# A change to a kernel

A Trainium2 kernel in raw Bass. Each change is traced through the code before it is run; then its result is given, and at the end why.

## The inputs

From the reference program:

~~~python
kernel_name = 'mk_decoder_preln_d1_seqx_r4_067e12'
~~~

The reference program's inputs, by name, type and shape:

~~~text
x: float32 [1, 2048, 256]
ctx_768: float32 [1, 1601, 192]
L0_attn_in_proj_w: float32 [1024, 256]
L0_attn_conv_w: float32 [512, 4]
L0_attn_conv_b: float32 [512]
L0_attn_x_proj_w: float32 [48, 512]
L0_attn_dt_proj_w: float32 [512, 16]
L0_attn_dt_proj_b: float32 [512]
L0_attn_A_log: float32 [512, 16]
L0_attn_D: float32 [512]
L0_attn_out_proj_w: float32 [256, 512]
L0_attn_norm_w: float32 [256]
L0_attn_ffn_w1: float32 [1024, 256]
L0_attn_ffn_b1: float32 [1024]
L0_attn_ffn_w2: float32 [256, 1024]
L0_attn_ffn_b2: float32 [256]
L0_attn_ffn_norm_w: float32 [256]
L0_xattn_Wq: float32 [256, 256]
L0_xattn_bq: float32 [256]
L0_xattn_Wk: float32 [192, 256]
L0_xattn_bk: float32 [256]
L0_xattn_Wv: float32 [192, 256]
L0_xattn_bv: float32 [256]
L0_xattn_Wo: float32 [256, 256]
L0_xattn_bo: float32 [256]
L0_ffn_norm_gamma: float32 [256]
L0_ffn_slot_norm_gamma: float32 [256]
L0_ffn_slot_embeds: float32 [8, 128, 256]
L0_ffn_w1: float32 [8, 256, 1024]
L0_ffn_b1: float32 [8, 1024]
L0_ffn_w2: float32 [8, 1024, 256]
L0_ffn_b2: float32 [8, 256]
~~~

## The kernel

This version passes the check below. Parts that the changes do not touch are left out, as marked.

~~~python
from contextlib import ExitStack
import concourse.bass as bass
from concourse import mybir
F32 = mybir.dt.float32
BF16 = mybir.dt.bfloat16
ALU = mybir.AluOpType
ACT = mybir.ActivationFunctionType
AX = mybir.AxisListType.X
P = 128
T = 2048
DM = 256
DK = DM // P
DI = 512
DB = DI // P
# ... lines 15 to 17 left out
FH = 1024
FB = FH // P
NH, HD = 16, 16
KV = 1601
KB = -(-KV // P)
# ... lines 23 to 26 left out
C = 512
NC = T // C
CT = C // P
TT = T // P
EARLY_LATE = [(0, TT - CT), (TT - CT, TT)]
# ... lines 32 to 45 left out
DP = DB // 2
# ... lines 47 to 53 left out
TERMS = [(0, 0), (0, 1), (1, 0), (1, 1), (0, 2), (2, 0)]
XR = len(TERMS) * HD
KCOLS = [(o, min(512, KV - o)) for o in range(0, KV, 512)]
KSENT = DK * len(TERMS)
# ... lines 58 to 66 stand in the diff
    return sum(len(m) for m in K_MARKS[:j]) + K_MARKS[j].index(what) + K_MARKS[j].count(what)
def q_count(c, what, k=DK - 1):
    marks = Q_MARKS[c]
    return sum(len(m) for m in Q_MARKS[:c]) + marks.index(what) + (k + 1 if marks.count(what) > 1 else 1)
CH = {}
_at = 0
for _n, _w in (("conv_w", DB * TAPS), ("conv_b", DB), ("dt_b", DB), ("a_log", DB * NS), ("skip", DB),
               ("ffn_b1", FB), ("bq", DK), ("bk", DK), ("moe_b1", NE * FB)):
# ... lines 75 to 77 left out
def decoder_layer(nc, x_d, ctx_d, win_d, xproj_d, dtw_d, wout_d, w1_d, w2_d, wq_d, wk_d, wv_d, wo_d,
                  chan_d, scales_d, rows_d, slots_d, mw1_d, mw2_d, mb2_d, out_d, bc_scratch, kx_d, qx_d, vx_d):
    with ExitStack() as ctx:
# ... lines 81 to 139 left out
        vx = a.take(KB, NH, 2 * HD)
# ... lines 141 to 158 left out
        gate = m.take(FB, C)
# ... lines 160 to 162 left out
        w2 = m.take(FB, DM)
# ... lines 164 to 198 left out
        kf = Stack(hsum_at).take(DK, 512)
        ksq = Stack(h1_at).take(DK, 512)
# ... lines 201 to 211 left out
        xat = [xat_loop, xat_loop, xat_tail, xat_tail]
        qf_loop = Stack(a0t_at).take(DK, C)
        qf = [qf_loop, qf_loop, Stack(zs_at).take(DK, C), Stack(zs_at + DB * C).take(DK, C)]
# ... lines 215 to 245 left out
        hid = e2.take(2, FB, P)
# ... lines 247 to 257 left out
        for n in range(NW):
            e4 = Stack(at_slots if n == 0 else at_lg + (n - 1) * (DK * FH + FB * DM))
            mw.append((e4.take(DK, FH), e4.take(FB, DM)))
        e5 = Stack(at_slots + NE * DM)
        junk4 = e5.take(NE, DM)
        S = {name: sem(name) for name in """
            x_first w_first w_mamba consts prep_act prep_dve mamba_done
st1 ve1 rs1 a0_ready a0t_ps a0t_ready z_ps u_ps u_raw z_ready hist_in conv_step u_ready
            xdbl_ps xdbl_ready bc_stored b_even b_odd c_even c_odd dt_ps head_ready sp_in sp_act sp_step delta_ready
            du_ready da_ready dbu_ready scan_done carry_done hc_ready pair_ready y_acc skip_done
            yz_ready op_ps hsum_ready ss1 ms1 rms1 h1_ready h1t_ps h1t_ready ff1_ps g_ready ff2_ps
            r_ready ss2 ms2 rms2 rn_ready x1_ready
            w_attn w_out w_ffn row_out k_ps k_act kr_ready kx_out kx_in v_ps vx_ready vx_out vx_init
            st2  ve3 rs3 xa_ready xat_ps q_act q_ps qr_ready qp_done qx_out qx_in
# ... lines 272 to 308 left out
        def _(sp):
# ... lines 310 to 325 left out
            def store_keys(j, n):
                o, w = KCOLS[j]
                sp.wait_ge(S["k_act"], k_count(j, "kp%d" % n))
                for r, (_, b) in enumerate(TERMS):
                    if b == n:
                        for k in range(DK):
                            sp.dma_start(kx_d[HD * r:HD * r + HD, HALF * k:HALF * k + HALF, o:o + w],
                                         kp[n][:, k, 0:w]).then_inc(S["kx_out"], 16)
            def store_values(v):
                b, nb = VPAIRS[v]
                if v and v % 2 == 0:
                    sp.wait_ge(S["vx_out"], 16 * v)
                sp.wait_ge(S["vx_ready"], v + 1)
                sp.dma_start(vx_d[:, b:b + nb, :], vst[v % VST][:, 0:nb].rearrange("p b h d -> p b (h d)")).then_inc(S["vx_out"], 16)
            def store_queries(c, n):
                for r, (b, _) in enumerate(TERMS):
                    if b == n:
                        for k in range(DK):
                            sp.dma_start(qx_d[c, HD * r:HD * r + HD, HALF * k:HALF * k + HALF, :],
                                         qp[c][n][:, k, :]).then_inc(S["qx_out"], 16)
            def load_queries(c):
                sp.wait_ge(S["qx_out"], 16 * KSENT * (c + 1))
                landed = S["qx_in"] if c else S["kx_in"]
                sp.dma_start(qx[0:XR, c], qx_d[c, 0:XR, :, :]).then_inc(landed, 16)
                sp.dma_start(qx[XR:XR + 1, c], qx_d[c, XR:XR + 1, :, :]).then_inc(landed, 16)
            def load_ffn():
                sp.wait_ge(S["vx_out"], 16 * len(VPAIRS))
                sp.wait_ge(S["kx_out"], 16 * KSENT * len(KCOLS))
                sp.wait_ge(S["row_out"], 16 * (NC + 1))
                sp.dma_start(wout, wout_d).then_inc(S["w_out"], 16)
# ... lines 356 to 393 stand in the diff
                c, n = q // NS, q % HP * BG
                sp.dma_start(flat(bg[:, q % 2]), bc_scratch[c:c + 1, n:n + BG, :].rearrange("o n t -> o (n t)").to_broadcast([P, BG * C])).then_inc(b_in[q % 2], 16)
            def load_c(q):
                if q >= 2:
# ... lines 398 to 405 left out
            for c in range(NC):
                sp.wait_ge(S["bc_stored"], c * 16 + 16)
                for i in range(NS):
                    load_b(c * NS + i)
                    if c or i:
                        load_c(c * NS + i - 1)
                    if i == 10 and c + 1 < NC:
                        store_bc(c + 1)
                    keys_and_values_out(c * NS + i)
# ... lines 415 to 420 stand in the diff
            load_queries(0)
            load_queries(1)
            sp.dma_start(wo, wo_d).then_inc(S["w_attn"], 16)
            sp.wait_ge(S["mamba_done"], ENGINES)
            sp.dma_start(se, slots_d).then_inc(S["w_slots"], 16)
            for c in range(2, NC):
                for n in range(3):
                    sp.wait_ge(S["qp_done"], 3 * (c - 2) + n + 1)
                    store_queries(c, n)
# ... lines 430 to 454 left out
        def _(pool):
# ... lines 456 to 492 left out
            def key_rest(j, n):
                pool.wait_ge(S["k_act"], k_count(j, "kp1" if n else "ksq"))
                w = KCOLS[j][1]
                pool.tensor_tensor(kf[:, :, 0:w], kf[:, :, 0:w], kp[n][:, :, 0:w], ALU.subtract).then_inc(S["kr_ready"], 1)
            def query_root(c):
                pool.wait_ge(S["ve3"], c + 1)
                rsqrt(rstd[:, c * CT:c * CT + CT], ve[:, c * CT:c * CT + CT], CT).then_inc(S["rs3"], 1)
            def query_rest(c, n):
                pool.wait_ge(S["q_act"], q_count(c, "qp1" if n else "qsq"))
                pool.tensor_tensor(flat(qf[c]), flat(qf[c]), flat(qp[c][n]), ALU.subtract).then_inc(S["qr_ready"], 1)
# ... lines 503 to 508 left out
            pool.memset(zero_row[0:NH, :], 0.0).then_inc(S["vx_init"], 1)
            layer_norm_root(0)
            for c in range(NC):
# ... lines 512 to 539 stand in the diff
            query_root(2)
            second_root(NC - 1)
            pool.wait_ge(S["rms2"], NC)
            pool.sem_inc(S["mamba_done"], 1)
            query_root(3)
# ... lines 545 to 557 left out
        def _(act):
# ... lines 559 to 583 left out
            def step_input(c, p):
                h = c * DP + p
                if h:
                    act.wait_ge(S["du_ready"], h)
                for x in range(DP):
                    d = DP * p + x
                    act.wait_ge(S["dt_ps"], h * DP + x + 1)
                    act.activation(sp_exp[:, x], work(x), ACT.Abs, bias=ch("dt_b")[:, d:d + 1]).then_inc(S["sp_act"], 1)
                    act.activation(delta[:, d], work(x), ACT.Relu, bias=ch("dt_b")[:, d:d + 1]).then_inc(S["sp_in"], 1)
# ... lines 593 to 600 left out
            def head_decays(c, p):
                h = c * DP + p
                act.wait_ge(S["delta_ready"], h + 1)
# ... lines 604 to 627 left out
            def first_squares(c):
                for i in range(CT):
                    act.wait_ge(S["hsum_ready"], c * 2 + i // 2 + 1)
# ... lines 631 to 635 left out
            def hidden(c, f0):
                for f in range(f0, f0 + 2):
                    act.wait_ge(S["ff1_ps"], c * FB + f + 1)
                    act.activation(gate[:, f], work(f), ACT.Gelu,
                                   bias=ch("ffn_b1")[:, f:f + 1]).then_inc(S["g_ready"], 1)
            def second_squares(c):
                for i in range(CT):
                    act.wait_ge(S["r_ready"], c * 2 + i // 2 + 1)
                    act.activation(junk[:, i], h1[:, i], ACT.Square, accum_out=sq3[:, i:i + 1]).then_inc(S["ss2"], 1)
# ... lines 645 to 651 stand in the diff
                for k in range(DK):
                    act.wait_ge(S["k_ps"], DK * j + k + 1)
                    if k and j == len(KCOLS) - 1:
                        act.wait_ge(S["v_ps"], len(VPAIRS))
                    act.activation(kf[:, k, 0:w], work(k)[:, 0:w], ACT.Identity, bias=ch("bk")[:, k:k + 1]).then_inc(S["k_act"], 1)
                act.wait_ge(S["k_act"], k_count(j, "kf"))
                act.activation(kp[0][:, :, 0:w], kf[:, :, 0:w], ACT.Copy).then_inc(S["k_act"], 1)
                act.activation(ksq[:, :, 0:w], kf[:, :, 0:w], ACT.Square).then_inc(S["k_act"], 1)
            def key_part(j, n):
                w = KCOLS[j][1]
                act.wait_ge(S["kr_ready"], 2 * j + n)
                act.activation(kp[n][:, :, 0:w], kf[:, :, 0:w], ACT.Copy).then_inc(S["k_act"], 1)
            def key_lengths(j):
                w = -(-KCOLS[j][1] // P) * NH
                act.wait_ge(S["kn_ps"], j + 1)
                act.activation(n_all[:, j * 4 * NH:j * 4 * NH + w], ps[:, 7, 0:w], ACT.Copy).then_inc(S["k_act"], 1)
            def values(v):
                b, nb = VPAIRS[v]
# ... lines 670 to 672 left out
                if v >= VST:
                    act.wait_ge(S["vx_out"], 32 * ((v - VST) // 2 + 1))
# ... lines 675 to 680 left out
            def turned_query(c):
                if c:
                    act.wait_ge(S["q_act"], q_count(c - 1, Q_MARKS[c - 1][-1]))
                for k in range(DK):
                    act.wait_ge(S["xat_ps"], c * DK + k + 1)
                    act.activation(xat[c][:, k], query_bank(c, 2, k), ACT.Copy).then_inc(S["q_act"], 1)
            def query_parts(c):
                if c < 2:
                    act.wait_ge(S["skip_done"], (NC - 1) * DP)
                    act.wait_ge(S["du_ready"], (NC - 1) * DP)
                if c == 1:
                    act.wait_ge(S["qx_out"], 16 * KSENT)
                for k in range(DK):
                    act.wait_ge(S["q_ps"], c * DK + k + 1)
                    act.activation(qf[c][:, k], query_bank(c, 4, k), ACT.Identity, bias=ch("bq")[:, k:k + 1]).then_inc(S["q_act"], 1)
                act.wait_ge(S["q_act"], q_count(c, "qf"))
                if c < 2:
                    act.activation(flat(qp[c][0]), flat(qf[c]), ACT.Copy).then_inc(S["q_act"], 1)
                act.activation(flat(xat[c]), flat(qf[c]), ACT.Square).then_inc(S["q_act"], 1)
            def query_part(c, n):
                act.wait_ge(S["qr_ready"], 2 * c + n)
                act.activation(flat(qp[c][n]), flat(qf[c]), ACT.Copy).then_inc(S["q_act"], 1)
            def query_lengths(c):
                act.wait_ge(S["qn_ps"], c + 1)
                at_col = NK + c * CT * NH
                act.activation(n_all[:, at_col:at_col + CT * NH], ps[:, 7 if c < 2 else 2, 0:CT * NH], ACT.Copy).then_inc(S["q_act"], 1)
# ... lines 707 to 715 left out
            step_input(0, 0)
# ... lines 717 to 719 left out
            decays(0)
            for c in range(NC):
                more = c + 1 < NC
# ... lines 723 to 743 stand in the diff
                            gate_input(c + 1, d)
                        for d in range(i - 14, i - 12):
# ... lines 746 to 752 stand in the diff
                    if i == 23 and more:
                        step_exp(c + 1, 0)
# ... lines 755 to 789 stand in the diff
            first_squares(NC - 1)
            turned_h1(NC - 1)
            for f in range(0, FB, 2):
                hidden(NC - 1, f)
            turned_query(2)
            second_squares(NC - 1)
            query_parts(2)
            query_lengths(2)
            act.wait_ge(S["ss2"], NC * CT)
            act.sem_inc(S["mamba_done"], 1)
            turned_query(3)
            query_parts(3)
            query_lengths(3)
# ... lines 803 to 855 left out
            for x in range(NE):
                if x >= 2:
                    act.wait_ge(S["eo_ps"], x - 1)
                for f in range(FB):
                    if f % 4 == 0:
                        act.wait_ge(S["h_ps"], 2 * x + f // 4 + 1)
                    act.activation(hid[:, x % 2, f], ps[:, 2 * (x % 2) + f // 4, tok(f % 4)], ACT.Gelu,
                                   bias=ch("moe_b1")[:, x * FB + f:x * FB + f + 1]).then_inc(S["hid_ready"], 1)
        @block.vector
        def _(dve):
# ... lines 866 to 924 left out
            def step_size(c, p):
                h = c * DP + p
                half = flat(delta[:, DP * p:DP * p + DP])
                dve.wait_ge(S["sp_in"], h * DP + DP)
                dve.wait_ge(S["sp_step"], h * 3 + 3)
                dve.tensor_tensor(half, half, flat(sp_cor), ALU.add).then_inc(S["delta_ready"], 1)
            def step_channels(c, p):
                h = c * DP + p
                dve.wait_ge(S["delta_ready"], h + 1)
# ... lines 934 to 963 left out
            def gated(c, p):
                h = c * DP + p
                dve.wait_ge(S["y_acc"], (h + 1) * HP)
                dve.wait_ge(S["z_ready"], c * DB + DP * (p + 1))
                half = flat(zs[:, c % 2, DP * p:DP * p + DP])
                dve.tensor_tensor(half, banks(0, DP), half, ALU.mult).then_inc(S["yz_ready"], 1)
            def first_residual(c, b):
                dve.wait_ge(S["op_ps"], c * 2 + b + 1)
                if c == 0 and b == 0:
                    dve.wait_ge(S["k_act"], k_count(len(KCOLS) - 1, "kp2"))
                dve.tensor_tensor(flat(hsum[:, 2 * b:2 * b + 2]), work(b), flat(a0[:, c % 3, 2 * b:2 * b + 2]),
                                  ALU.add).then_inc(S["hsum_ready"], 1)
# ... lines 976 to 991 left out
            def second_norm(c):
                dve.wait_ge(S["rms2"], c + 1)
                for i in range(CT):
                    dve.scalar_tensor_tensor(h1[:, i], h1[:, i], rstd3[:, i:i + 1], scales[:, 1, :],
                                             ALU.mult, ALU.mult).then_inc(S["rn_ready"], 1)
            def mamba_out(c):
                dve.wait_ge(S["rn_ready"], c * CT + CT)
                dve.tensor_tensor(xtile(c * CT, CT), xtile(c * CT, CT), h1, ALU.add).then_inc(S["x1_ready"], 1)
            def query_stats(c):
                dve.wait_ge(S["x1_ready"], c + 1)
                for t in range(c * CT, c * CT + CT):
                    dve.bn_stats(stat[:, t, :], xt[:, t, :]).then_inc(S["st2"], 1)
            def query_variance(c):
                t0, t1 = c * CT, c * CT + CT
                dve.wait_ge(S["st2"], 2 * t0 + CT)
                for t in range(t0, t1):
                    dve.bn_aggr(mv[:, t, :], stat[:, t, :]).then_inc(S["st2"], 1)
                dve.wait_ge(S["st2"], 2 * t1)
                dve.tensor_scalar(ve[:, t0:t1], mv[:, t0:t1, 1], 1e-5, None, ALU.add).then_inc(S["ve3"], 1)
            def normed_query(c):
                if c == 0:
                    dve.wait_ge(S["z_ready"], NC * DB)
                else:
                    dve.wait_ge(S["xat_ps"], c * DK)
                dve.wait_ge(S["rs3"], c + 1)
                for i in range(CT):
                    t = c * CT + i
                    dve.tensor_scalar(xa[c][:, i], xt[:, t, :], mv[:, t, 0:1], rstd[:, t:t + 1],
                                      ALU.subtract, ALU.mult).then_inc(S["xa_ready"], 1)
            def between(c, i):
                more = c + 1 < NC
                if c == 0:
                    if i == 1:
                        norm_stats(1)
                    if i == 2:
                        norm_moments(1)
# ... lines 1028 to 1061 stand in the diff
                        norm_stats(c + 2)
                    if i == 16:
                        norm_moments(c + 2)
# ... lines 1065 to 1081 stand in the diff
                    if i == 25:
                        step_rest(c + 1, 0)
                    if i == 26:
                        step_sum(c + 1, 0)
# ... lines 1086 to 1109 left out
            gated(NC - 1, 1)
            second_residual(NC - 2)
            second_mean(NC - 2)
            for b in range(2):
                first_residual(NC - 1, b)
            second_norm(NC - 2)
            mamba_out(NC - 2)
# ... lines 1117 to 1119 left out
            query_stats(2)
            query_variance(2)
            normed_query(2)
            dve.wait_ge(S["k_act"], k_count(len(KCOLS) - 1, "lengths"))
# ... lines 1124 to 1131 left out
            second_norm(NC - 1)
            mamba_out(NC - 1)
            dve.wait_ge(S["x1_ready"], NC)
            dve.sem_inc(S["mamba_done"], 1)
            query_stats(3)
            query_variance(3)
            normed_query(3)
            dve.wait_ge(S["q_act"], q_count(NC - 1, "lengths"))
# ... lines 1140 to 1156 left out
            for c in range(2, NC):
                dve.wait_ge(S["q_act"], q_count(c, "lengths"))
                for n in range(3):
                    dve.tensor_copy(flat(qp[c][n]), flat(qf[c])).then_inc(S["qp_done"], 1)
                    if n < 2:
                        dve.wait_ge(S["qp_done"], 3 * (c - 2) + n + 1)
                        dve.tensor_tensor(flat(qf[c]), flat(qf[c]), flat(qp[c][n]), ALU.subtract).then_inc(S["qr_ready"], 1)
# ... lines 1164 to 1234 left out
            early, late = EARLY_LATE
# ... lines 1236 to 1239 left out
            for t in range(*late):
                dve.bn_stats(stat[:, t, :], xt[:, t, :]).then_inc(S["st5"], 1)
            token_moments(*late)
# ... lines 1243 to 1246 left out
            token_mean_square(1, *late)
            normed_tokens(4, early[1])
            token_scale(1, *late)
            normed_tokens(*late)
# ... lines 1251 to 1285 left out
        def _(pe):
# ... lines 1287 to 1296 left out
            def key_lengths(j):
                o, w = KCOLS[j]
                pe.wait_ge(S["k_act"], k_count(j, "ksq"))
                for b in range(0, w, P):
                    n = min(P, w - b)
                    for k in range(DK):
                        at_col = b // P * NH + k * HALF
                        last = mm(ps[0:n, 7, at_col:at_col + HALF], ksq[:, k, b:b + n], sel[:, :], start=True, stop=True)
                last.then_inc(S["kn_ps"], 1)
            def values(v):
                b0, nb = VPAIRS[v]
# ... lines 1308 to 1314 left out
            def keys_and_values(i):
                if i == 1:
                    pe.wait_ge(S["sp_in"], DP)
                    keys(0)
                if i == 10:
                    pe.wait_ge(S["u_raw"], 2 * DB)
                    key_lengths(0)
# ... lines 1322 to 1331 stand in the diff
                if i == 23:
                    pe.wait_ge(S["sp_in"], DB + DP)
                    key_lengths(2)
                if 24 <= i < 30:
                    if i == 25:
                        pe.wait_ge(S["k_act"], k_count(2, "lengths"))
# ... lines 1338 to 1353 left out
            def project_query(c):
                if c == 0:
                    pe.wait_ge(S["w_out"], 16 * 2)
                for k in range(DK):
                    for x in range(DK):
                        if k == 0:
                            pe.wait_ge(S["q_act"], q_count(c, "xat", x))
                        last = mm(query_bank(c, 4, k), wq[:, x, tok(k)], xat[c][:, x], start=(x == 0), stop=(x == DK - 1))
                    last.then_inc(S["q_ps"], 1)
            def query_lengths(c):
                pe.wait_ge(S["q_act"], q_count(c, "qsq"))
                for i in range(CT):
                    for k in range(DK):
                        at_col = i * NH + k * HALF
# ... lines 1368 to 1387 stand in the diff
                    pe.wait_ge(S["sp_in"], (c - 1) * DB + DB)
                for k in range(DK):
                    for i in range(CT):
                        if k == 0:
# ... lines 1392 to 1404 left out
            def gates(c, d):
                if d < 2:
                    pe.wait_ge(S["u_raw"], c * DB + DP + d + 1)
                    if c == 1:
                        pe.wait_ge(S["k_act"], k_count(1, "kf"))
                    if c >= 2:
                        pe.wait_ge(S["hsum_ready"], (c - 2) * 2 + d + 1)
# ... lines 1412 to 1421 left out
            def step_input(c, p):
                if p == 0:
                    pe.wait_ge(S["xdbl_ready"], c + 1)
                    pe.wait_ge(S["z_ready"], c * DB + DB)
                    if c == 1:
                        pe.wait_ge(S["k_act"], k_count(2, "kf"))
                    if c >= 2:
                        pe.wait_ge(S["h1t_ready"], (c - 2) * DK + DK)
                else:
                    pe.wait_ge(S["sp_in"], c * DB + DP)
                    if c == 0:
                        pe.wait_ge(S["k_act"], k_count(0, "kf"))
                    if c == 1:
                        pe.wait_ge(S["vx_ready"], len(VPAIRS))
                        pe.wait_ge(S["k_act"], k_count(len(KCOLS) - 1, "lengths"))
# ... lines 1437 to 1446 left out
            def add_states(j):
                if j in SUMMED:
                    pe.wait_ge(S["pair_ready"], SUMMED.index(j) + 1)
# ... lines 1450 to 1453 left out
                        last = mm(bank(x), ident[:, :], state(2 * j + s)[:, x], start=False,
                                  stop=(j % HP == HP - 1 and (j in SUMMED or s == 1)))
                last.then_inc(S["y_acc"], 1)
            def out_project(c, i):
# ... lines 1458 to 1465 stand in the diff
                    if c + 1 < NC:
                        pe.wait_ge(S["sp_in"], (c + 1) * DB + DB)
                for d in range(DB):
                    last = mm(work(i // 2)[:, part(i % 2)], zs[:, c % 2, d, tok(i)], wout[:, d],
                              start=(d == 0), stop=(d == DB - 1))
                if i % 2:
                    last.then_inc(S["op_ps"], 1)
            def turn_h1(c):
# ... lines 1474 to 1480 stand in the diff
                            pe.wait_ge(S["h1_ready"], c * CT + i + 1)
                        last = turn(work(k)[:, tok(i)], h1[:, i, tok(k)])
                    last.then_inc(S["h1t_ps"], 1)
            def hidden(c, f):
                if f == 0:
                    if c == 0:
                        pe.wait_ge(S["w_ffn"], 16 * 2)
                    pe.wait_ge(S["h1t_ready"], c * DK + DK)
                    if c + 2 < NC:
# ... lines 1490 to 1495 stand in the diff
            def ffn_out(c, i, h):
                acc = work(i // 2)[:, part(i % 2)]
# ... lines 1498 to 1503 stand in the diff
                    if i % 2:
                        last.then_inc(S["ff2_ps"], 1)
            turn_input(0)
# ... lines 1507 to 1512 left out
            step_input(0, 0)
            pe.wait_ge(S["w_mamba"], 16 * 3)
            pe.wait_ge(S["prep_dve"], 2 + DB)
            pe.wait_ge(S["w_attn"], 16 * 3)
            for c in range(NC):
# ... lines 1518 to 1547 stand in the diff
                        hidden(c - 1, i - 23)
                        hidden(c - 1, i - 22)
                    if i in (30, 31) and c and more:
                        ffn_out(c - 1, i - 30, 0)
                        ffn_out(c - 1, i - 30, 1)
                    if c == 0:
                        keys_and_values(i)
                    if c == 1 and i == 1:
                        pe.wait_ge(S["vx_ready"], len(VPAIRS))
# ... lines 1557 to 1571 stand in the diff
            turn_h1(NC - 1)
            for f in range(FB):
                hidden(NC - 1, f)
            turn_query(2)
            for s in range(2 * CT):
                ffn_out(NC - 1, s // 2, s % 2)
# ... lines 1578 to 1580 left out
            query_lengths(2)
            pe.wait_ge(S["q_act"], q_count(2, "lengths"))
            turn_query(3)
            project_query(3)
            query_lengths(3)
# ... lines 1586 to 1595 left out
            pe.wait_ge(S["kx_in"], 16 * 5)
# ... lines 1597 to 1626 left out
            def attend(c, v, first):
# ... lines 1628 to 1634 left out
                for x in range(G):
                    last = mm(ps[2 * HD * x:2 * HD * x + 2 * HD, 6 + g % 2, :], vx[0:n, b, G * g + x, :],
# ... lines 1637 to 1747 left out
            for x in range(NE + 1):
                if x < NE:
                    pe.wait_ge(S["slt_ready"], x + 1)
                    pe.wait_ge(w_exp[x % NW], 32 * (x // NW + 1))
                    if x >= 2:
                        pe.wait_ge(S["hid_ready"], FB * (x - 1))
                    for f in range(FB):
# ... lines 1755 to 1759 left out
                if x >= 1:
# ... lines 1761 to 1764 left out
                    for f in range(FB):
                        pe.wait_ge(S["hid_ready"], FB * y + f + 1)
                        mm(acc, hid[:, y % 2, f], mw[y % NW][1][:, f], start=(f == 0), stop=False)
                    mm(acc, ones[0:1, :], b2[0:1, y, :], start=False, stop=True).then_inc(S["eo_ps"], 1)
            for t in range(TT):
                if t >= 8:
                    pe.wait_ge(S["res_ready"], t - 7)
                if t == 0:
                    pe.wait_ge(S["hid_ready"], FB * NE)
# ... lines 1774 to 1780 left out
def kernel(x, ctx_768, L0_attn_in_proj_w, L0_attn_conv_w, L0_attn_conv_b, L0_attn_x_proj_w, L0_attn_dt_proj_w,
# ... lines 1782 to 1797 left out
    ins = {
# ... lines 1799 to 1819 left out
        "mw2": np.asarray(L0_ffn_w2).reshape(NE, FB, P, DM).transpose(0, 2, 1, 3),
# ... lines 1821 to 1830 left out
    vx = nc.dram_tensor("vx_scratch", (P, KB, NH * 2 * HD), F32, kind="Internal").ap()
    decoder_layer(nc, *args, out, scratch, kx, qx, vx)
    r = run(nc, [arrays], core_ids=[0])
    return r.results[0]["out"].reshape(1, T, DM)
~~~

## The check

Each version is built for the chip and then run in the instruction-level simulator with its race detector on. The run must end, and the outputs must be finite and agree with the reference within bounds. A version can fail by a data race, a semaphore race, a deadlock, NaN or inf, wrong values, a read of memory that it has not written, or a refusal by the build. The simulator fills memory that was never written with NaN and refuses most reads of bytes that still belong to an earlier tile.

## Change 1, to the kernel above

~~~diff
--- before.py
+++ after.py
@@ -58,9 +58,9 @@
 NK = KB * NH
 VPAIRS = [(b, min(2, KB - b)) for b in range(0, KB, 2)]
 VST = 3
-K_MARKS = [["kf", "kf", "kp0", "ksq", "kp1", "kp2", "lengths"]] * 3 + [["kf", "kf", "kp0", "ksq", "kp1", "lengths", "kp2"]]
-Q_MARKS = [["xat", "xat", "qf", "qf", "qp0", "qsq", "qp1", "qp2", "lengths"],
-           ["xat", "xat", "qf", "qf", "qp0", "qsq", "qp1", "lengths", "qp2"],
+K_MARKS = [["kf", "kf", "kp0", "ksq", "kp1", "kp2", "lengths"]] * 2 + [["kf", "kf", "kp0", "ksq", "kp1", "lengths", "kp2"]] * 2
+Q_MARKS = [["xat", "xat", "qf", "qf", "qp0", "qsq", "lengths", "qp1", "qp2"],
+           ["xat", "xat", "qf", "qf", "qp0", "qsq", "lengths", "qp1", "qp2"],
            ["xat", "xat", "qf", "qf", "qsq", "lengths"],
            ["xat", "xat", "qf", "qf", "qsq", "lengths"]]
 def k_count(j, what):
@@ -356,38 +356,37 @@
                 for dst, src in ((w1, w1_d), (w2, w2_d)):
                     sp.dma_start(dst, src).then_inc(S["w_ffn"], 16)
             def keys_and_values_out(q):
-                if q in (4, 9, 12):
-                    store_keys((4, 9, 12).index(q), 0)
-                if q in (5, 9, 13):
-                    store_keys((5, 9, 13).index(q), 1)
-                if q in (6, 10, 14):
-                    store_keys((6, 10, 14).index(q), 2)
+                if q in (4, 9, 14):
+                    store_keys((4, 9, 14).index(q), 0)
+                if q in (5, 10, 15):
+                    store_keys((5, 10, 15).index(q), 1)
+                if q in (6, 11, 16):
+                    store_keys((6, 11, 16).index(q), 2)
                 if q in (14, 15, 16):
                     store_values(2 * q - 28)
                     store_values(2 * q - 27)
                 if q == 17:
                     store_values(6)
-                if q in (17, 18, 19):
-                    store_keys(3, q - 17)
+                if q == 18:
+                    store_keys(3, 0)
                 if q == 19:
+                    store_keys(3, 1)
+                if q == 20:
+                    store_keys(3, 2)
                     load_ffn()
             def queries_out(q):
                 if q == 0:
                     sp.wait_ge(S["hist_in"], NC)
                     sp.dma_start(wq, wq_d).then_inc(S["w_out"], 16)
-                if q in (6, 11):
-                    sp.wait_ge(S["q_act"], q_count(q // 11, "qp0"))
-                    store_queries(q // 11, 0)
-                if q in (7, 12):
-                    sp.wait_ge(S["q_act"], q_count(q // 12, "qp1"))
-                    store_queries(q // 12, 1)
                 if q in (8, 13):
-                    sp.wait_ge(S["q_act"], q_count(q // 13, "qp2"))
-                    store_queries(q // 13, 2)
-                if q == 14:
-                    sp.wait_ge(S["delta_ready"], NC * DP)
-                    sp.wait_ge(S["vx_out"], 16 * len(VPAIRS))
-                    sp.dma_start(vx.rearrange("p b h d -> p b (h d)"), vx_d).then_inc(S["kx_in"], 16)
+                    sp.wait_ge(S["q_act"], q_count(q // 13, "qp0"))
+                    store_queries(q // 13, 0)
+                if q in (10, 15):
+                    sp.wait_ge(S["q_act"], q_count(q // 15, "qp1"))
+                    store_queries(q // 15, 1)
+                if q == 11:
+                    sp.wait_ge(S["q_act"], q_count(0, "qp2"))
+                    store_queries(0, 2)
             def load_b(q):
                 if q >= 2:
                     sp.wait_ge(S["dbu_ready"], 2 * BG * (q - 1))
@@ -415,6 +414,11 @@
                     if c == NC - 1:
                         queries_out(i)
             load_c(NC * NS - 1)
+            sp.wait_ge(S["q_act"], q_count(1, "qp2"))
+            store_queries(1, 2)
+            sp.wait_ge(S["delta_ready"], NC * DP)
+            sp.wait_ge(S["vx_out"], 16 * len(VPAIRS))
+            sp.dma_start(vx.rearrange("p b h d -> p b (h d)"), vx_d).then_inc(S["kx_in"], 16)
             sp.wait_ge(S["y_acc"], NC * NP)
             sp.dma_start(kx[0:XR], kx_d[0:XR, :, :]).then_inc(S["kx_in"], 16)
             sp.dma_start(kx[XR:XR + 1], kx_d[XR:XR + 1, :, :]).then_inc(S["kx_in"], 16)
@@ -512,28 +516,28 @@
                 for i in range(NU):
                     w = c * NU + i
                     scan_input(w)
-                    if c == 0 and i in (3, 13, 21):
-                        key_rest((3, 13, 21).index(i), 0)
-                    if c == 0 and i in (6, 16, 23):
-                        key_rest((6, 16, 23).index(i), 1)
-                    if c == 1 and i in (0, 2):
-                        key_rest(3, i // 2)
+                    if c == 0 and i in (5, 15, 25):
+                        key_rest((5, 15, 25).index(i), 0)
+                    if c == 0 and i in (8, 18, 28):
+                        key_rest((8, 18, 28).index(i), 1)
+                    if c == 1 and i in (2, 5):
+                        key_rest(3, i // 5)
                     if c == NC - 1:
-                        if i in (2, 10):
-                            query_root(i // 10)
-                        if i in (9, 18):
-                            query_rest(i // 18, 0)
-                        if i in (11, 20):
-                            query_rest(i // 20, 1)
+                        if i in (4, 16):
+                            query_root(i // 16)
+                        if i in (15, 26):
+                            query_rest(i // 26, 0)
+                        if i in (18, 29):
+                            query_rest(i // 29, 1)
                     if w % 2 == 0 and w // 2 - 2 in SUMMED:
                         add_pair(w // 2 - 2)
-                    if i == 2 and c == 0:
+                    if i == 5 and c == 0:
                         layer_norm_root(1)
-                    if i == 5 and c >= 2:
+                    if i == (7 if c + 1 < NC else 9) and c >= 2:
                         second_root(c - 2)
-                    if i == 15 and c >= 1:
+                    if i == (17 if c + 1 < NC else 14) and c >= 1:
                         first_root(c - 1)
-                    if i == 18 and c + 2 < NC:
+                    if i == 19 and c + 2 < NC:
                         layer_norm_root(c + 2)
             second_root(NC - 2)
             first_root(NC - 1)
@@ -645,7 +649,7 @@
             def key_parts(j):
                 w = KCOLS[j][1]
                 if j:
-                    act.wait_ge(S["k_act"], k_count(j - 1, "lengths"))
+                    act.wait_ge(S["k_act"], k_count(j - 1, K_MARKS[j - 1][-1]))
                     act.wait_ge(S["kx_out"], 16 * KSENT * j)
                 else:
                     act.wait_ge(S["row_out"], 16 * (NC + 1))
@@ -723,21 +727,21 @@
                 for i in range(NU):
                     if c * NU + i + 1 < NW_ALL:
                         decays(c * NU + i + 1)
-                    if i == 3 and c >= 2:
+                    if i == (3 if more else 5) and c >= 2:
                         second_squares(c - 2)
-                    if i == 4:
+                    if i == (4 if more else 5):
                         step_input(c, 1)
-                    if i == 5:
+                    if i == (5 if more else 6):
                         step_exp(c, 1)
                         step_log(c, 1)
                     if i == 6 and more:
                         turned_input(c + 1)
-                    if i == 9:
+                    if i == (9 if more else 10):
                         head_decays(c, 1)
                     if i in (8, 10) and more:
                         conv_input(c + 1, i - 8)
                         conv_input(c + 1, i - 7)
-                    if i == 13 and c:
+                    if i == (13 if more else 10) and c:
                         first_squares(c - 1)
                     if i in (14, 16) and more:
                         for d in range(i - 14, i - 12):
@@ -746,7 +750,7 @@
                             channel(c + 1, d)
                     if i == 18 and more:
                         rank_b_c(c + 1)
-                    if i == 20 and c:
+                    if i == (20 if more else 16) and c:
                         turned_h1(c - 1)
                     if i == 22 and more:
                         step_input(c + 1, 0)
@@ -755,35 +759,35 @@
                         step_log(c + 1, 0)
                     if i in (24, 26, 28, 30) and c and more:
                         hidden(c - 1, i - 24)
-                    if i in (22, 24, 26, 28) and not more:
-                        hidden(c - 1, i - 22)
+                    if i in (17, 19, 21, 24) and not more:
+                        hidden(c - 1, 2 * (17, 19, 21, 24).index(i))
                     if c == 0:
-                        if i in (2, 12, 20, 31):
-                            key_parts((2, 12, 20, 31).index(i))
-                        if i in (5, 15, 22):
-                            key_part((5, 15, 22).index(i), 1)
-                        if i in (8, 17, 24):
-                            key_part((8, 17, 24).index(i), 2)
-                        if i in (11, 19, 24):
-                            key_lengths((11, 19, 24).index(i))
+                        if i in (2, 12, 22, 31):
+                            key_parts((2, 12, 22, 31).index(i))
+                        if i in (5, 15, 25):
+                            key_part((5, 15, 25).index(i), 1)
+                        if i in (8, 18, 28):
+                            key_part((8, 18, 28).index(i), 2)
+                        if i in (11, 18, 25):
+                            key_lengths((11, 18, 25).index(i))
                         if i >= 25:
                             values(i - 25)
                     if c == 1:
-                        if i in (1, 3):
-                            key_part(3, i // 2 + 1)
+                        if i in (2, 5):
+                            key_part(3, i // 5 + 1)
                         if i == 2:
                             key_lengths(3)
                     if c == NC - 1:
-                        if i in (6, 15):
-                            turned_query(i // 15)
-                        if i in (8, 17):
-                            query_parts(i // 17)
-                        if i in (10, 19):
-                            query_part(i // 19, 1)
-                        if i in (14, 19):
-                            query_lengths(i // 19)
-                        if i in (12, 21):
-                            query_part(i // 21, 2)
+                        if i in (11, 20):
+                            turned_query(i // 20)
+                        if i in (12, 23):
+                            query_parts(i // 23)
+                        if i in (14, 25):
+                            query_lengths(i // 25)
+                        if i in (15, 26):
+                            query_part(i // 26, 1)
+                        if i in (18, 29):
+                            query_part(i // 29, 2)
                     if i == 28 and more:
                         head_decays(c + 1, 0)
             second_squares(NC - 2)
@@ -1028,34 +1032,35 @@
                         norm_variance(1)
                     if i == 4:
                         normed_input(1)
-                if i == 2 and c >= 2:
+                late = 0 if more else 1
+                if i == 2 and c:
+                    gated(c - 1, 1)
+                if i == 2 + 2 * late and c >= 2:
                     second_residual(c - 2)
-                if i == 3 and c:
-                    gated(c - 1, 1)
-                if i == 4 and c >= 2:
+                if i == 4 + 2 * late and c >= 2:
                     second_mean(c - 2)
-                if i == 6:
+                if i == 6 + late:
                     step_rounded(c, 1)
-                    if c >= 2:
-                        second_norm(c - 2)
-                if i == 7:
+                if i == 6 + 2 * late and c >= 2:
+                    second_norm(c - 2)
+                if i == 7 + late:
                     step_rest(c, 1)
-                    if c >= 2:
-                        mamba_out(c - 2)
-                if i == 8:
+                if i == 7 + 2 * late and c >= 2:
+                    mamba_out(c - 2)
+                if i == 8 + late:
                     step_sum(c, 1)
                     step_size(c, 1)
-                if i == 9:
+                if i == 9 + late:
                     step_channels(c, 1)
-                if i == 10:
+                if i == 10 + late:
                     step_heads(c, 1)
                 if i in (9, 10, 11, 12) and more:
                     convolution(c + 1, i - 9)
                 if i == 13 and more:
                     conv_keep(c + 1)
-                if i in (12, 13) and c:
-                    first_residual(c - 1, i - 12)
-                if i == 14 and c:
+                if i in (12 - 4 * late, 13 - 4 * late) and c:
+                    first_residual(c - 1, i - 12 + 4 * late)
+                if i == 14 - 3 * late and c:
                     first_mean(c - 1)
                 if c + 2 < NC:
                     if i == 15:
@@ -1065,17 +1070,17 @@
                         norm_variance(c + 2)
                     if i == 20:
                         normed_input(c + 2)
-                if i == 17 and c:
+                if i == 17 - 3 * late and c:
                     first_norm(c - 1)
-                if i == 19:
+                if i == 18:
                     gated(c, 0)
                 if c == NC - 1:
-                    if i in (0, 8):
-                        query_stats(i // 8)
-                    if i in (1, 9):
-                        query_variance(i // 9)
-                    if i in (4, 12):
-                        normed_query(i // 12)
+                    if i in (0, 12):
+                        query_stats(i // 12)
+                    if i in (1, 13):
+                        query_variance(i // 13)
+                    if i in (5, 16):
+                        normed_query(i // 16)
                 if more:
                     if i == 24:
                         step_rounded(c + 1, 0)
@@ -1322,10 +1327,10 @@
                 if i == 11:
                     pe.wait_ge(S["k_act"], k_count(0, "lengths"))
                     keys(1)
-                if i == 18:
+                if i == 17:
                     pe.wait_ge(S["z_ready"], 2 * DB)
                     key_lengths(1)
-                if i == 19:
+                if i == 18:
                     pe.wait_ge(S["xdbl_ready"], 2)
                     pe.wait_ge(S["k_act"], k_count(1, "lengths"))
                     keys(2)
@@ -1368,20 +1373,21 @@
                         last = mm(ps[:, 7 if c < 2 else 2, at_col:at_col + HALF], xat[c][:, k, tok(i)], sel[:, :], start=True, stop=True)
                 last.then_inc(S["qn_ps"], 1)
             def queries(i):
-                if i == 5:
-                    pe.wait_ge(S["sp_in"], NC * DB)
+                if i == 10:
+                    pe.wait_ge(S["hsum_ready"], 2 * (NC - 1))
                     turn_query(0)
-                if i == 7:
+                if i == 11:
                     project_query(0)
                 if i == 13:
-                    pe.wait_ge(S["hsum_ready"], 2 * (NC - 1))
                     query_lengths(0)
-                if i == 14:
-                    pe.wait_ge(S["q_act"], q_count(0, "lengths"))
+                if i == 19:
+                    pe.wait_ge(S["g_ready"], (NC - 2) * FB + 4)
                     turn_query(1)
-                if i == 16:
+                if i == 22:
+                    pe.wait_ge(S["g_ready"], (NC - 2) * FB + 6)
                     project_query(1)
-                if i == 18:
+                if i == 24:
+                    pe.wait_ge(S["g_ready"], (NC - 2) * FB + 8)
                     query_lengths(1)
             def turn_input(c):
                 if c:
@@ -1458,8 +1464,6 @@
                 if i == 0:
                     if c == 0:
                         pe.wait_ge(S["w_out"], 16)
-                    if c == NC - 2:
-                        pe.wait_ge(S["q_act"], q_count(0, "qf"))
                     pe.wait_ge(S["yz_ready"], c * DP + DP)
                     if c + 2 < NC:
                         pe.wait_ge(S["u_raw"], (c + 2) * DB + DB)
@@ -1474,7 +1478,7 @@
                 if c + 2 < NC:
                     pe.wait_ge(S["xdbl_ready"], c + 3)
                 elif c == NC - 2:
-                    pe.wait_ge(S["q_act"], q_count(1, "lengths"))
+                    pe.wait_ge(S["q_act"], q_count(0, "lengths"))
                 for k in range(DK):
                     for i in range(CT):
                         if k == 0:
@@ -1490,6 +1494,8 @@
                         pe.wait_ge(S["sp_in"], (c + 2) * DB + DP)
                 if f >= 2:
                     pe.wait_ge(S["g_ready"], c * FB + f - 1)
+                if c == NC - 2 and f in (4, 6):
+                    pe.wait_ge(S["q_act"], q_count(1, "xat" if f == 4 else "qf"))
                 for k in range(DK):
                     last = mm(work(f), w1[:, k, tok(f)], h1t[:, k], start=(k == 0), stop=(k == DK - 1))
                 last.then_inc(S["ff1_ps"], 1)
@@ -1498,6 +1504,8 @@
                 for f in range(h * FB // 2, (h + 1) * FB // 2):
                     if i == 0 and f == 0:
                         pe.wait_ge(S["g_ready"], c * FB + FB)
+                    if i == 2 and f == 0 and c == NC - 2:
+                        pe.wait_ge(S["q_act"], q_count(1, "lengths"))
                     mm(acc, gate[:, f, tok(i)], w2[:, f], start=(f == 0), stop=False)
                 if h:
                     last = mm(acc, ones[0:1, :], rows[0:1, 0, :], start=False, stop=True)
@@ -1518,30 +1526,35 @@
                 more = c + 1 < NC
                 for i in range(NU):
                     w = c * NU + i
-                    if i < 2 and c >= 2:
-                        ffn_out(c - 2, 2 + i, 0)
-                        ffn_out(c - 2, 2 + i, 1)
+                    if i == 3 and more:
+                        step_input(c, 1)
+                    if i == (19 if more else 15) and c:
+                        turn_h1(c - 1)
                     if i in (3, 19):
                         skip(c, i // 16)
                     if w >= 3 and w % 2:
                         add_states((w - 3) // 2)
-                    if i == 3:
+                    if i < 2 and c >= 2:
+                        ffn_out(c - 2, 2 + i, 0)
+                        ffn_out(c - 2, 2 + i, 1)
+                    if i == 4 and not more:
                         step_input(c, 1)
                     if i == 5 and more:
                         turn_input(c + 1)
                     if i in (7, 9) and more:
                         channels(c + 1, i - 7)
                         channels(c + 1, i - 6)
-                    if i in (10, 11) and c:
+                    if i in (10, 11) and c and more:
                         out_project(c - 1, 2 * i - 20)
                         out_project(c - 1, 2 * i - 19)
+                    if i in (6, 7) and not more:
+                        out_project(c - 1, 2 * i - 12)
+                        out_project(c - 1, 2 * i - 11)
                     if i in (13, 15) and more:
                         gates(c + 1, i - 13)
                         gates(c + 1, i - 12)
                     if i == 17 and more:
                         rank_b_c(c + 1)
-                    if i == 19 and c:
-                        turn_h1(c - 1)
                     if i == 21 and more:
                         step_input(c + 1, 0)
                     if i in (23, 25, 27, 29) and c and more:
@@ -1557,15 +1570,15 @@
                         key_lengths(3)
                     if not more:
                         queries(i)
-                        if i in (21, 23, 25, 27):
-                            hidden(c - 1, i - 21)
-                            hidden(c - 1, i - 20)
-                        if i >= 29:
-                            ffn_out(c - 1, i - 29, 0)
-                            ffn_out(c - 1, i - 29, 1)
+                        if i in (16, 18, 20, 23):
+                            f = 2 * (16, 18, 20, 23).index(i)
+                            hidden(c - 1, f)
+                            hidden(c - 1, f + 1)
+                        if i in (25, 26, 28, 29):
+                            s = (25, 26, 28, 29).index(i)
+                            ffn_out(c - 1, s, 0)
+                            ffn_out(c - 1, s, 1)
             add_states(NC * NP - 1)
-            ffn_out(NC - 2, 3, 0)
-            ffn_out(NC - 2, 3, 1)
             pe.wait_ge(S["r_ready"], 2 * (NC - 1))
             for i in range(CT):
                 out_project(NC - 1, i)
~~~

### Trace

1. The hunks in diff order.
 - `K_MARKS`, `Q_MARKS`: "lengths" precedes "kp2" for j=2 as well. It precedes "qp1" for queries 0 and 1.
 - SP: new tick numbers for key and query stores. `store_queries(1, 2)` and the `vx` load move behind the loop (`kx_out`, `qx_out`, `kx_in`).
 - Pool: new ticks for `key_rest`, `query_root`, `query_rest` and the norm roots (`kr_ready`, `rs3`, `qr_ready`).
 - ACT: `key_parts` waits for the last mark. `key_parts` ticks go (2, 12, 20, 31) -> (2, 12, 22, 31), and parts, lengths, queries and the last chunk are retimed.
 - DVE: `late` shifts the last chunk. `gated` moves to ticks 2 and 18.
 - PE: `key_lengths(1)` moves to 17 and `keys(2)` to 18. Query work is interleaved with `hidden`, with new `q_act`/`g_ready` waits. `turn_h1` and `step_input(c, 1)` run earlier within their tick.

2. Marks against ACT order.
 - j=0: parts at 2, kp1 at 5, kp2 at 8, lengths at 11.
 - j=1: 12, 15, 18, then lengths at 18, which the text places after `key_part`.
 - j=2: 22, kp1 at 25, lengths at 25, kp2 at 28.
 - j=3: 31, then in chunk 1 kp1 and lengths at 2, kp2 at 5, since `i // 5 + 1` gives 1 and 2.
 - Query 0: 11, 12, 14, 15, 18. Query 1: 20, 23, 25, 26, 29.
 Every list agrees with its marks.

3. SP stores. Can `qx_out` be met by the wrong DMAs? ACT `query_parts(1)` waits 16*12 = 192 before it writes "qp0" of query 1. SP's `store_queries(1, 0)` waits for that "qp0". The first 192 therefore come only from query 0. The key stores follow the same pattern through `kx_out` 192*j. `kx_in` still receives five DMAs: vx, two kx and two qx. Closed by `act.wait_ge(S["qx_out"], 16 * KSENT)`.

4. Pool. Does the moved root starve DVE? In chunk 3 `second_root(1)` is at Pool tick 9, while DVE `second_norm(1)` is at tick 8. Pool must run one tick ahead of DVE. The body of `scan_input`, which bounds that lead, is left out, so nothing is concluded. `ms2` comes from DVE tick 6, so its own input precedes it.

5. PE in chunk 3. Do the queries and `hidden` collide in the work banks?
 - `turn_query(1)` at 19 waits `g_ready` 16+4. `hidden` f=4 at 20 waits "xat" of query 1.
 - `project_query(1)` at 22 waits 16+6. f=6 at 23 waits "qf".
 - `query_lengths(1)` at 24 waits 16+8. `ffn_out` with i=2 waits "lengths".
 ACT serves these as gate 2,3 at 19, xat at 20, gate 4,5 at 21, qf at 23 and gate 6,7 at 24. Each producer comes no later than its consumer's need, so these waits close the place.

6. PE in chunk 0, third key block. `keys(2)` is at tick 18 and waits `xdbl_ready` 2 and `k_count(1, "lengths")` = 7+7 = 14. ACT reaches 14 at its tick 18, after `key_part(1, 2)`, for which Pool's `key_rest(1, 1)` also stands at 18. Nothing printed blocks this, so `keys(2)` can issue and raise `k_ps`.

7. The ACT consumer of those banks is `key_parts(2)`, now at tick 22. Who waits for it? PE at tick 21 of chunk 0 has `if i == 21 and more: step_input(c + 1, 0)`. For c == 1, p == 0 that function holds `pe.wait_ge(S["k_act"], k_count(2, "kf"))`. The count is 14 + index 0 + count 2 = 16. PE therefore cannot issue the matmuls of `step_input(1, 0)` until ACT has finished both `kf` activations of block 2.

8. Is ACT free to issue them? Its tick 22 in text order is:
 - `decays(23)`
 - `if i == 22 and more: step_input(c + 1, 0)`
 - later, `if c == 0: if i in (2, 12, 22, 31): key_parts(...)`

 ACT `step_input(1, 0)` has h = 1*2+0 = 2, and its first x waits `act.wait_ge(S["dt_ps"], h * DP + x + 1)`, which is 5.

9. Could `dt_ps` be 5 already? ACT's own waits show the numbering: `step_input(0, 0)` consumes 1 and 2, and `step_input(0, 1)` consumes 3 and 4. PE has run only those two calls, the prologue `step_input(0, 0)` and the tick-3 `step_input(0, 1)`. The fifth belongs to PE `step_input(1, 0)`, which is stopped at `k_act` >= 16.

10. Could `k_act` be 16 without `key_parts(2)`? Up to tick 21 ACT issues 7 marks for j=0 and 7 for j=1, 14 in all. `key_part(2, 1)` and `key_lengths(2)` are at 25. Only ACT raises `k_act` in the printed lines, and marks 15 and 16 are the two `kf` activations of `key_parts(2)`. ACT executes one in-order stream, so it cannot pass the `dt_ps` wait to reach them. The Trainium skill describes the ScalarE queue as strict FIFO.

11. Did the old ticks avoid this? `key_parts(2)` was at ACT tick 20, two ticks before `step_input(1, 0)`, so `k_act` reached 16 first. The neighbouring blocks stay sound. PE `step_input(0, 1)` at 3 needs "kf" of j=0 from ACT tick 2, while ACT's own `step_input(0, 1)` is at 4. PE `gates(1, d)` at 13 needs "kf" of j=1 from ACT tick 12, before ACT's `gate_input` at 14. Only block 2 now lands on the wrong side.

12. The remaining places, briefly.
 - PE `step_input(1, 1)` at chunk 1 tick 3 needs "lengths" of j=3 from ACT tick 2, before ACT's own step input at 4.
 - DVE `gated(0, 1)` at chunk 1 tick 2 needs `y_acc` 16 from PE w=33, possibly through Pool's `add_pair(15)` at w=34. That stands behind `key_rest(3, 0)`, which needs only ACT tick 31.
 - `turn_h1(2)` at PE tick 15 needs "lengths" of query 0 from ACT tick 14.
 None of these precedes the stop in chunk 0.

13. Weighing. ACT at chunk 0 tick 22 waits `dt_ps` >= 5. PE at tick 21 waits `k_act` >= 16. Each increment lies behind the other engine's wait in program order, whatever the timing. The other engines then drain their inputs and stop. No earlier race or bad read shows in the printed lines, so the forecast is a deadlock in the first chunk.

Verdict before the run: it deadlocks (chance of passing: 2 in 100).

### Result

The version deadlocked.

~~~text
DeadlockException: Deadlock detected!
simulate(): machine quiescent with 36 timeline(s) still parked — deadlock:
  core 0 I-1521: parked on SemWait { wait: SyncWait { sync_type: semaphore, id: 127, ant_name: Some("dt_ps"), wait_mode: sem_ge_imm, wait_value: Some(5), wait_reg: None }, receive_overhead_ns: 8 }
  core 0 I-159: parked on SemWait { wait: SyncWait { sync_type: semaphore, id: 165, ant_name: Some("k_act"), wait_mode: sem_ge_imm, wait_value: Some(17), wait_reg: None }, receive_overhead_ns: 0 }
  core 0 I-3871: parked on SemWait { wait: SyncWait { sync_type: semaphore, id: 134, ant_name: Some("da_ready"), wait_mode: sem_ge_imm, wait_value: Some(50), wait_reg: None }, receive_overhead_ns: 7 }
  core 0 I-5837: parked on SemWait { wait: SyncWait { sync_type: semaphore, id: 165, ant_name: Some("k_act"), wait_mode: sem_ge_imm, wait_value: Some(16), wait_reg: None }, receive_overhead_ns: 29 }
[cut]
~~~

## Trying a fix

Steps 7 to 10 found this: `dt_ps` >= 5 is ACT in `step_input(1, 0)`, and `k_act` >= 16 is PE's `k_count(2, "kf")`. SP's 17 is `kp0`; `da_ready` 50 follows. The message is cut. `key_parts(2)` must precede ACT's tick 22; tick 21 suffices.

~~~diff
--- before.py
+++ after.py
@@ -763,6 +763,6 @@
                         hidden(c - 1, 2 * (17, 19, 21, 24).index(i))
                     if c == 0:
-                        if i in (2, 12, 22, 31):
-                            key_parts((2, 12, 22, 31).index(i))
+                        if i in (2, 12, 21, 31):
+                            key_parts((2, 12, 21, 31).index(i))
                         if i in (5, 15, 25):
                             key_part((5, 15, 25).index(i), 1)
~~~

At tick 21 ACT raises marks 15 and 16 before its `dt_ps` wait, so PE can issue `step_input(1, 0)`. SP already stood at 17, past `store_keys(1, 2)`, so `kx_out` 384 is reachable. No count or mark order changes. The risk is a fault in chunks 1 to 3 that the stop hid, such as Pool's `second_root` one tick behind DVE's `second_norm`; the parked state suggests that Pool likely has the lead this needs. Chance of passing: 83 in 100.

The patched version passed the check.

The pass confirms that tick 21 removes the cycle; the version was not run on a chip. The patch cures the fault and gives up one tick of the change's delay for `key_parts(2)`. "must precede ACT's tick 22" is too strong: a place inside tick 22 before `step_input(c + 1, 0)` would also break the cycle. The claim that the parked state suggests Pool's lead had no support: the four printed parked lines do not give Pool's position, the message is cut, and the body of `scan_input` is left out. The printed lines show no other place to mend.

## Why change 1 failed

The deciding rule is in the code: each increment stands behind the other engine's wait, in program order. Before the change, `key_parts(2)` at ACT tick 20 kept both `kf` marks ahead of `step_input(1, 0)`. The PSUM page of the Trainium skill adds that ScalarE's queue is strict FIFO and that matmuls start and complete in program order. A chip would hang too (not run).

The trace in hindsight. The forecast of a deadlock was right, and by the real cause. Steps 7 to 10 decided it, and they hold. The patched version's pass shows that step 4's open question about Pool's lead in chunk 3 does not stop the simulated run. Step 4 left it open because the body of `scan_input` is left out, and it missed that chunk 2 has the same order, with `second_root(0)` at Pool tick 7 and `second_norm(0)` at DVE tick 6. Step 1 is false where it says that `turn_h1` and `step_input(c, 1)` only run earlier within their tick: in the last chunk `turn_h1` moves from PE tick 19 to 15 and `step_input(c, 1)` from 3 to 4. The deadlock does not turn on this. Step 12's readings of later chunks also fit that pass. No second fault showed.

To carry over. When a block is moved to another tick of one engine's program, list the other engines' waits on its marks and check that it still precedes, in text order within the tick too, every wait of its own engine that can be met only by increments which those engines issue, directly or through another engine, after their waits on the marks.
